# A change to a kernel

A Trainium2 kernel in raw Bass. Each change is traced through the code before it is run; then its result is given, and at the end why.

## The inputs

From the reference program:

~~~python
kernel_name = 'mk_sandwich_d1_jaxref_r8_d82a95'
~~~

The reference program's inputs, by name, type and shape:

~~~text
L0_attn_hidden_states: float32 [2, 1024, 128]
L0_attn_w_q: float32 [128, 128]
L0_attn_w_k: float32 [128, 128]
L0_attn_w_v: float32 [128, 128]
L0_attn_w_b: float32 [128, 4]
L0_attn_conv_q_w: float32 [128, 4]
L0_attn_conv_k_w: float32 [128, 4]
L0_attn_conv_v_w: float32 [128, 4]
L0_attn_fir1: float32 [128, 1]
L0_attn_fir3: float32 [128, 3]
L0_attn_fir7: float32 [128, 7]
L0_attn_fir15: float32 [128, 15]
L0_attn_fir31: float32 [128, 31]
L0_attn_gate_w1: float32 [156, 256]
L0_attn_gate_b1: float32 [256]
L0_attn_gate_w2: float32 [256, 28]
L0_attn_gate_b2: float32 [28]
L0_attn_norm_w: float32 [32]
L0_attn_w_o: float32 [128, 128]
L0_ffn_Wg: float32 [16, 128]
L0_ffn_W1: float32 [16, 128, 128]
L0_ffn_W2: float32 [16, 64, 128]
L0_ffn_Ws1: float32 [128, 256]
L0_ffn_Ws2: float32 [128, 128]
~~~

## The kernel

This version passes the check below. Parts that the changes do not touch are left out, as marked.

~~~python
import concourse.bass as bass
from concourse import mybir
from contextlib import ExitStack
import numpy as np
NB, SEQ, D = 2, 1024, 128
H, DH, C = 4, 32, 32
TILES = 4
TB = SEQ // TILES
TT = NB * TB
NCH = TB // C
G = NB * NCH
A = 4
Q = TB // A
FIRS = (31, 15, 7, 3)
MS = [(k + 3 + 3) // 4 for k in FIRS]
MX = MS[0]
NS = 7
STREAM = (4, 3, 2, 1, 0, 5, 6)
E, HE, HS = 16, 64, 128
PAIRS = E // 2
LN_EPS, L2_EPS, RMS_EPS, GATE_EPS = 1e-5, 1e-6, 1e-5, 0.02
LEVELS = 5
C_ID = 0
C_ONES = 128
C_I32 = 256
C_LOW = 288
C_UP = 320
C_LEV = 352
C_HEAD = 512
C_SEL = 512 + 1024
C_END = C_SEL + PAIRS * 128
# ... lines 32 to 48 left out
def build(nc, x_dram, w_q, w_k, w_v, w_b, conv_q, conv_k, conv_v, fir1, fir3, fir7, fir15, fir31,
          gate_w1, gate_b1, gate_w2, gate_b2, norm_w, w_o, Wg, W1, W2, Ws1, Ws2, consts, out):
    f32, bf16 = mybir.dt.float32, mybir.dt.bfloat16
    ALU, ACT, AX = mybir.AluOpType, mybir.ActivationFunctionType, mybir.AxisListType
    ctx = ExitStack()
    with ctx:
        def sb(name, shape, dt=f32):
            return ctx.enter_context(nc.sbuf_tensor(name, shape, dt))
        def sem(name):
            return ctx.enter_context(nc.semaphore(name))
        cst = sb("cst", [128, C_HEAD])
# ... lines 60 to 72 left out
        wtap = sb("wtap", [128, 3, 4, 128])
# ... lines 74 to 96 left out
        x_all = sb("x_all", [128, TILES, A, 128])
        st = sb("st", [128, A, 6])
        mv = sb("mv", [128, A, 2])
        rs = sb("rs", [128, 3, 2 * A * H])
        rnT = sb("rnT", [2 * A * H, 128])
        spare = sb("spare", [1, 1])
        xn = sb("xn", [128, A, 128])
        xnT = sb("xnT", [128, NB, 3 + TB])
        kqs = sb("kqs", [128, 2, TT])
        vF = sb("vF", [128, TT])
        vP = sb("vP", [128, TT])
        sq = sb("sq", [128, 2, TT])
        kq = sb("kq", [128, G, 2, C])
        beta = sb("beta", [128, TT])
# ... lines 111 to 114 left out
        LT = sb("LT", [128, G, C])
        X = sb("X", [128, G, C])
        XT = sb("XT", [128, G, C])
        M1 = sb("M1", [128, G, C])
# ... lines 119 to 121 left out
        S = sb("S", [128, 2, NB, DH])
# ... lines 123 to 126 left out
        SM = sb("SM", [128, NS, A, H, DH])
# ... lines 128 to 140 left out
        y1 = sb("y1", [128, A, 128])
        x1 = sb("x1", [128, A, 128])
        x2n = y1
# ... lines 144 to 153 left out
        cwT = sb("cwT", [48, TT], bf16)
        zT = oT
        PS = ctx.enter_context(nc.psum_tensor("PS", [128, 8 * 512], f32))
        def bank(i, n=1):
            return PS[:, 512 * i:512 * (i + n)]
        w_in = sem("w_in")
        w_late = sem("w_late")
# ... lines 161 to 165 left out
        toep_ready = sem("toep_ready")
        dve = sem("dve")
        poolc = sem("poolc")
        names = """xn_ready xnT_ps xnT_ready halo qkv_ps beta_ps kq_silu sq_done silu_done vP_done beta_exp
             v4_halo v4_ready ssq_ps rn_ready rnT_ps rnT_ready rnF_ps kq_ready gram_ps x_ready m1_ps m1_ready
             m2_ps T_ready ks_ps r_ready u_ps u_ready ds_ps s_ready o_ps oF_ready fir_ps fir_out vt_ps vt_out
             dt_ps dt_out mix_in stat_ready statT_ps statT_ready hid_ps hid_ready logit_ps z_ready zabs z_exp
# ... lines 173 to 197 left out
        W_IN, W_LATE = 16 * len(early), 16 * len(late)
# ... lines 199 to 245 left out
        def _(eng):
# ... lines 247 to 251 left out
            def tokens_to_features(k):
                if not isinstance(k, int):
                    eng.wait_ge(s["beta_ps"], k)
                    eng.wait_ge(s["hid_ps"], 2 * k)
                eng.activation(xnT[:, :, 0:3], xnT[:, :, TB:TB + 3], ACT.Copy).then_inc(s["halo"], 1)
                eng.wait_ge(s["xnT_ps"], k + 1)
                eng.wait_ge(s["halo"], k + 1)
                eng.activation(xnT[:, :, 3:3 + TB].rearrange("p b (q a) -> p a q b", a=A),
                               bank(0).rearrange("p (a q b) -> p a q b", a=A, b=NB), ACT.Copy).then_inc(s["xnT_ready"], 1)
            def silus(k):
                eng.wait_ge(s["qkv_ps"], k + 1)
                eng.activation(kqs[:, 0, :], bank(1), ACT.Silu)
                eng.activation(kqs[:, 1, :], bank(2), ACT.Silu).then_inc(s["kq_silu"], 1)
                eng.wait_ge(s["kq_silu"], k + 1)
                eng.activation(sq[:, :, :], kqs[:, :, :], ACT.Square).then_inc(s["sq_done"], 1)
                eng.activation(vF[:, :], bank(3), ACT.Silu).then_inc(s["silu_done"], 1)
                eng.activation(vP[:, :].rearrange("p (a q b) -> p b q a", a=A, b=NB),
                               bank(3).rearrange("p (b q a) -> p b q a", a=A, b=NB), ACT.Silu).then_inc(s["vP_done"], 1)
                eng.wait_ge(s["beta_ps"], k + 1)
                eng.activation(beta[:, :], bank(0), ACT.Tanh, scale=0.5).then_inc(s["beta_exp"], 1)
                eng.activation(v4[:, :, 0:8, :], v4[:, :, Q:Q + 8, :], ACT.Copy).then_inc(s["v4_halo"], 1)
                eng.wait_ge(s["silu_done"], k + 1)
                eng.wait_ge(s["v4_halo"], k + 1)
                for h in range(H):
                    for b in range(4):
                        t = eng.activation(v4[32 * b:32 * b + 32, h, 8:8 + Q, :],
                                           vF[32 * h:32 * h + 32, :].rearrange("p (n q a) -> p q n a", n=NB, a=4)[:, :, :, b],
                                           ACT.Copy)
                t.then_inc(s["v4_ready"], 1)
            def scan_u(k, n):
                eng.wait_ge(s["u_ps"], NCH * k + n + 1)
                eng.activation(u[:, :, :], bank(0)[:, 64:128].rearrange("p (b i) -> p b i", b=NB), ACT.Copy).then_inc(s["u_ready"], 1)
            def fir_out(k, h):
                if h == 0 and not isinstance(k, int):
                    eng.wait_ge(s["mixed"], k)
                eng.wait_ge(s["fir_ps"], 4 * k + h + 1)
                eng.activation(SM[:, 0:4, :, h, :],
                               bank((7, 3)[h % 2]).rearrange("p (s a c) -> p s a c", s=4, a=A),
                               ACT.Copy).then_inc(s["fir_out"], 1)
            def v_stream(k):
                eng.wait_ge(s["vt_ps"], k + 1)
                eng.activation(SM[:, 6, :, :, :].rearrange("p a h c -> p (a h c)"), bank(2), ACT.Copy).then_inc(s["vt_out"], 1)
            def delta_stream(k):
                eng.wait_ge(s["dt_ps"], k + 1)
                eng.activation(SM[:, 5, :, :, :].rearrange("p a h c -> p (a h c)"), bank(3), ACT.Copy).then_inc(s["dt_out"], 1)
            def gate_statistics(k):
                eng.wait_ge(s["statT_ps"], k + 1)
                eng.activation(statT.rearrange("s (b q a) -> s a q b", b=NB, a=A),
                               bank(0)[0:NS * H, :].rearrange("s (a q b) -> s a q b", a=A, b=NB),
                               ACT.Copy, scale=1.0 / DH).then_inc(s["statT_ready"], 1)
            def gate(k):
                for i in range(2):
                    eng.wait_ge(s["hid_ps"], 2 * k + i + 1)
                    eng.activation(hid[:, i, :].rearrange("p (a q b) -> p b q a", a=A, b=NB),
                                   bank(4 + i).rearrange("p (b q a) -> p b q a", a=A, b=NB), ACT.Gelu, bias=gb1[:, i:i + 1]).then_inc(s["hid_ready"], 1)
                eng.wait_ge(s["z_ready"], k + 1)
                eng.activation(za[:, :, :], z[:, :, :], ACT.Abs).then_inc(s["zabs"], 1)
                eng.wait_ge(s["zabs"], k + 1)
                eng.activation(ze[:, :, :], za[:, :, :], ACT.Exp, scale=-1.0).then_inc(s["z_exp"], 1)
                eng.wait_ge(s["z_exp"], k + 1)
                eng.activation(zl[:, :, :], ze[:, :, :], ACT.Ln, bias=one[:, :]).then_inc(s["z_ln"], 1)
            def o_features(k):
                eng.wait_ge(s["oT_ps"], k + 1)
                eng.activation(oT[:, :], bank(6), ACT.Copy).then_inc(s["oT_ready"], 1)
            def x2_features(k):
                eng.wait_ge(s["x2T_ps"], k + 1)
                eng.activation(x2T[:, :], bank(6), ACT.Copy).then_inc(s["x2T_ready"], 1)
            def router_exp(k):
                eng.wait_ge(s["re_in"], k + 1)
                eng.activation(re[:, :, :], rrep[:, :, :], ACT.Exp).then_inc(s["re_out"], 1)
            def expert(k, j):
                n = (PAIRS + 1) * k + j
                eng.wait_ge(s["gate_ps"], n + 1)
                if j >= 2:
                    eng.wait_ge(s["h_ready"], n - 1)
                eng.activation(sg[:, j % 2, :], bank(5), ACT.Silu).then_inc(s["sg_ready"], 1)
            def z_features(k):
                eng.wait_ge(s["z_ps"], (PAIRS + 1) * (k + 1))
                eng.activation(zT[:, :], bank(7), ACT.Copy).then_inc(s["zT_ready"], 1)
            def tile(one_, two):
                if two is not None:
                    gate_statistics(two)
                    gate(two)
                if one_ is not None:
                    tokens_to_features(one_)
                    silus(one_)
                if two is not None:
                    o_features(two)
                if one_ is not None:
                    for h in range(3):
                        fir_out(one_, h)
                if two is not None:
                    x2_features(two)
                    expert(two, 0)
                if one_ is not None:
                    fir_out(one_, 3)
                if two is not None:
                    router_exp(two)
                if one_ is not None:
                    v_stream(one_)
                for n in range(NCH):
                    if one_ is not None:
                        scan_u(one_, n)
                    if two is not None:
                        expert(two, n + 1)
                if two is not None:
                    z_features(two)
                if one_ is not None:
                    delta_stream(one_)
# ... lines 361 to 366 left out
        def _(eng):
            cnt = [0]
            base = [0]
            def carry_wait():
                V.memset(spare[0:1, 0:1], 0.0)
            def link(ins):
                cnt[0] += 1
                ins.then_inc(dve, 1)
                eng.wait_ge(dve, base[0] + cnt[0])
            V = nc.vector
            def bc(ap, n=G):
                return ap.unsqueeze(1).to_broadcast([128, n, 32])
            def inv_sqrt(n):
                v, y, t = rs[:, 0, 0:n], rs[:, 1, 0:n], rs[:, 2, 0:n]
                i32 = mybir.dt.int32
                link(V.tensor_scalar(y.bitcast(i32), v.bitcast(i32), 1, None, ALU.logical_shift_right))
                link(V.tensor_scalar(y.bitcast(i32), y.bitcast(i32), -1.0, float(0x5F3759DF), ALU.mult, ALU.add))
                for _ in range(3):
                    link(V.tensor_tensor(t, y, y, ALU.mult))
                    link(V.scalar_tensor_tensor(out=t, in0=t, scalar=-0.5, in1=v, op0=ALU.mult, op1=ALU.mult))
                    link(V.scalar_tensor_tensor(out=y, in0=t, scalar=1.5, in1=y, op0=ALU.add, op1=ALU.mult))
            def layer_norm(src, dst, ready=None, eps_=LN_EPS):
                for a in range(A):
                    t = V.bn_stats(st[:, a, :], src(a))
                link(t)
                carry_wait()
                for a in range(A):
                    t = V.bn_aggr(mv[:, a, :], st[:, a, :])
                link(t)
                link(V.tensor_scalar(rs[:, 0, 0:A], mv[:, :, 1], eps_, None, ALU.add))
                inv_sqrt(A)
                for a in range(A):
                    t = V.tensor_scalar(dst[:, a, :], src(a), mv[:, a, 0:1], rs[:, 1, a:a + 1],
                                        ALU.subtract, ALU.mult)
                if ready is not None:
                    t.then_inc(ready, 1)
                return t
            eng.wait_ge(w_in, W_IN)
            eng.wait_ge(init, 8)
            V.tensor_copy(identb[:, :], ident)
            V.tensor_copy(wb_rep[:, :, :], wb_raw[:, :].unsqueeze(2).to_broadcast([128, H, 32]))
# ... lines 408 to 426 left out
            def feature_groups(ap):
                return ap.rearrange("p (g i) -> p g i", g=G)
            def norm_x(k):
                xk = lambda a: x_all[:, bass.ds(k, 1), a, :].rearrange("p k d -> p (k d)")
                layer_norm(xk, xn, s["xn_ready"])
            def values_and_beta(k):
                eng.wait_ge(s["silu_done"], k + 1)
                V.transpose(vB[:, :, :], feature_groups(vF[:, :]))
                eng.wait_ge(s["beta_exp"], k + 1)
                link(V.tensor_scalar(beta[:, :], beta[:, :], 0.5, 0.5, ALU.mult, ALU.add))
                V.transpose(betaB[:, :, :], feature_groups(beta[:, :]))
            def inverse_norms(k):
                eng.wait_ge(s["ssq_ps"], k + 1)
                link(V.tensor_scalar(rs[:, 0, :], bank(1)[:, 0:2 * A * H], L2_EPS, None, ALU.add))
                inv_sqrt(2 * A * H)
                V.tensor_copy(rs[:, 2, :], rs[:, 1, :]).then_inc(s["rn_ready"], 1)
                eng.wait_ge(s["rnT_ps"], k + 1)
                V.tensor_copy(rnT[:, :], bank(1)[0:2 * A * H, 128:256]).then_inc(s["rnT_ready"], 1)
            def normalise(k):
                eng.wait_ge(s["rnF_ps"], k + 1)
                for i in range(2):
                    t = V.tensor_tensor(kq[:, :, i, :], feature_groups(kqs[:, i, :]), feature_groups(bank(1 + i)), ALU.mult)
                link(t)
                V.transpose(kB[:, :, :], kq[:, :, 0, :]).then_inc(s["kq_ready"], 1)
            def gram_out(k):
                eng.wait_ge(s["gram_ps"], k + 1)
                for f in range(2):
                    gram = bank(1 + f).rearrange("p (g w i) -> p g w i", g=G // 2, w=2)
                    gs = slice(8 * f, 8 * f + 8)
                    V.tensor_tensor(attnT[:, gs, :], gram[:, :, 1, :], bc(up, 8), ALU.mult)
                    t = V.tensor_tensor(tmpB[:, gs, :], gram[:, :, 0, :], bc(low, 8), ALU.mult)
                link(t)
                link(V.tensor_tensor(Lc[:, :, :], tmpB[:, :, :], betaB[:, :, :], ALU.mult))
                link(V.transpose(LT[:, :, :], Lc[:, :, :]))
                link(V.tensor_tensor(M1[:, :, :], Lc[:, :, :], bc(cst[:, C_LEV:C_LEV + 32]), ALU.mult))
                V.tensor_tensor(X[:, :, :], bc(eye32), M1[:, :, :], ALU.subtract).then_inc(s["x_ready"], 2)
                eng.wait_ge(s["x_ready"], 10 * k + 2)
                V.transpose(XT[:, :, :], X[:, :, :])
            def level_a(k, l):
                lev = cst[:, C_LEV + 32 * l:C_LEV + 32 * l + 32]
                for f in range(2):
                    eng.wait_ge(s["m1_ps"], 8 * k + 2 * (l - 1) + f + 1)
                    V.tensor_tensor(M1[:, 8 * f:8 * f + 8, :], bank(1 + f)[:, 0:256].rearrange("p (g i) -> p g i", g=8),
                                    bc(lev, 8), ALU.mult).then_inc(s["m1_ready"], 1)
            def level_b(k, l):
                for f in range(2):
                    gs = slice(8 * f, 8 * f + 8)
                    eng.wait_ge(s["m2_ps"], 8 * k + 2 * (l - 1) + f + 1)
                    V.tensor_tensor(X[:, gs, :], X[:, gs, :], bank(1 + f)[:, 256:512].rearrange("p (g i) -> p g i", g=8),
                                    ALU.subtract).then_inc(s["x_ready"], 1)
                    eng.wait_ge(s["x_ready"], 10 * k + 2 * l + f + 1)
                    if l < LEVELS - 1:
                        V.transpose(XT[:, gs, :], X[:, gs, :])
                    else:
                        link(V.transpose(XT[:, gs, :], X[:, gs, :]))
                        V.tensor_tensor(XT[:, gs, :], XT[:, gs, :], betaB[:, gs, :], ALU.mult).then_inc(s["T_ready"], 1)
            def scan_r(k, n):
                eng.wait_ge(s["ks_ps"], NCH * k + n + 1)
                V.tensor_tensor(r[:, :, :], vB[:, :, :].rearrange("p (b n) i -> p b n i", b=NB)[:, :, n, :],
                                bank(0)[:, 0:64].rearrange("p (b i) -> p b i", b=NB), ALU.subtract).then_inc(s["r_ready"], 1)
# ... lines 487 to 490 left out
            def stats(i):
                return V.tensor_reduce(out=stat[:, :, i, :], in_=SM[:, i, :, :, :], op=ALU.add, axis=AX.X,
                                       apply_absolute_value=True)
# ... lines 494 to 510 left out
            def delta_statistics(k):
                eng.wait_ge(s["dt_out"], k + 1)
                stats(5).then_inc(s["stat_ready"], 1)
            def logits_out(k):
                eng.wait_ge(s["logit_ps"], k + 1)
                V.tensor_tensor(z[:, :, :], bank(7)[:, 0:A * NS * H].rearrange("p (a n) -> p a n", a=A),
                                gb2[:, :, :].rearrange("p s h -> p (s h)").unsqueeze(1).to_broadcast([128, A, NS * H]), ALU.add).then_inc(s["z_ready"], 1)
            def mix(k):
                eng.wait_ge(s["z_ln"], k + 1)
                link(V.scalar_tensor_tensor(out=z[:, :, :], in0=z[:, :, :], scalar=0.0, in1=zl[:, :, :], op0=ALU.max, op1=ALU.add))
                zf = z[:, :, :].rearrange("p a (s h) -> p a s h", s=NS)
                link(V.tensor_scalar(z[:, :, :], z[:, :, :], GATE_EPS, None, ALU.add))
                link(V.tensor_reduce(out=wsum[:, :, :], in_=z[:, :, :].rearrange("p a (s h) -> p a h s", s=NS), op=ALU.add, axis=AX.X))
                link(V.reciprocal(wsum[:, :, :], wsum[:, :, :]))
                link(V.tensor_tensor(wt[:, :, :, :], zf, wsum[:, :, :].unsqueeze(2).to_broadcast([128, A, NS, H]), ALU.mult))
                def weigh(i, dst):
                    return V.tensor_tensor(dst, SM[:, i, :, :, :],
                                           wt[:, :, i, :].unsqueeze(3).to_broadcast([128, A, H, DH]), ALU.mult)
                weigh(0, acc[:, 0, :, :, :])
                link(weigh(1, prod[:, 1, :, :, :]))
                for i in range(1, NS):
                    t = V.tensor_tensor(acc[:, i % 2, :, :, :], acc[:, (i - 1) % 2, :, :, :], prod[:, i % 2, :, :, :], ALU.add)
                    if i < NS - 1:
                        t = weigh(i + 1, prod[:, (i + 1) % 2, :, :, :])
                    link(t)
                o = acc[:, (NS - 1) % 2, :, :, :]
                pr = prod[:, 0, :, :, :]
                link(V.tensor_tensor(pr, o, o, ALU.mult))
                link(V.tensor_reduce(out=ss[:, :, :], in_=pr, op=ALU.add, axis=AX.X))
                link(V.tensor_scalar(rs[:, 0, 0:A * H], ss[:, :, :].rearrange("p a h -> p (a h)"), 1.0 / DH, RMS_EPS, ALU.mult, ALU.add))
                inv_sqrt(A * H)
                V.tensor_tensor(pr, o, rs[:, 1, 0:A * H].rearrange("p (a h) -> p a h", a=A).unsqueeze(3).to_broadcast([128, A, H, DH]), ALU.mult).then_inc(s["mixed"], 1)
            def residual(k):
                eng.wait_ge(s["y_ps"], k + 1)
                link(layer_norm(lambda a: bank(4)[:, 128 * a:128 * a + 128], y1))
                link(V.tensor_tensor(x1[:, :, :], y1[:, :, :], x_all[:, bass.ds(k, 1), :, :].rearrange("p k a d -> p (k a) d"), ALU.add))
                layer_norm(lambda a: x1[:, a, :], x2n, s["x2_ready"])
            def router(k):
                eng.wait_ge(s["router_ps"], k + 1)
                link(V.tensor_copy(rl[:, :, :], bank(6)[:, 0:A * E].rearrange("p (a e) -> p a e", a=A)))
                carry_wait()
                for a in range(A):
                    t = V.max(top8[:, a, :], rl[:, a, :])
                link(t)
                V.tensor_tensor(rrep[:, :, :], rl[:, :, :], top8[:, :, 0:1].to_broadcast([128, A, E]), ALU.subtract).then_inc(s["re_in"], 1)
                V.tensor_copy(want2[:, :, 0:2], top8[:, :, 0:2])
                link(V.memset(want2[:, :, 2:8], 3.0e38))
                carry_wait()
                for a in range(A):
                    t = V.match_replace(out=cwr[:, 0, a, :], in_to_replace=want2[:, a, :], in_values=rl[:, a, :], imm_value=-3.0e38)
                link(t)
                link(V.tensor_tensor(cwr[:, 1, :, :], rl[:, :, :], cwr[:, 0, :, :], ALU.is_gt))
                eng.wait_ge(s["re_out"], k + 1)
                link(V.tensor_reduce(out=rsum[:, :], in_=re[:, :, :], op=ALU.add, axis=AX.X))
                link(V.reciprocal(rsum[:, :], rsum[:, :]))
                link(V.tensor_tensor(cw[:, :, :], re[:, :, :], cwr[:, 1, :, :], ALU.mult))
                link(V.tensor_tensor(cw[:, :, :], cw[:, :, :], rsum[:, :].unsqueeze(2).to_broadcast([128, A, E]), ALU.mult))
                link(V.tensor_copy(cw3[:, :, 0, :], cw[:, :, :]))
                link(V.tensor_tensor(cwr[:, 0, :, :], cw[:, :, :], cw3[:, :, 0, :], ALU.subtract))
                link(V.tensor_copy(cw3[:, :, 1, :], cwr[:, 0, :, :]))
                link(V.tensor_tensor(cwr[:, 1, :, :], cwr[:, 0, :, :], cw3[:, :, 1, :], ALU.subtract))
                V.tensor_copy(cw3[:, :, 2, :], cwr[:, 1, :, :]).then_inc(s["cw_ready"], 1)
                eng.wait_ge(s["cwT_ps"], k + 1)
                V.tensor_copy(cwT[:, :], bank(6)[0:48, 0:256].bitcast(bf16)).then_inc(s["cwT_ready"], 1)
            def weigh_expert(k, j):
                eng.wait_ge(s["sg_ready"], (PAIRS + 1) * k + j + 1)
                if j > 0:
                    eng.wait_ge(s["wts_ps"], PAIRS * k + j)
                    V.tensor_tensor(sc[:, j % 2, :], sg[:, j % 2, :], bank(6), ALU.mult).then_inc(s["sc_ready"], 1)
            def expert_hidden(k, j):
                n = (PAIRS + 1) * k + j
                if j > 0:
                    eng.wait_ge(s["sc_ready"], PAIRS * k + j)
                eng.wait_ge(s["up_ps"], n + 1)
                a_ = sc if j > 0 else sg
                if j >= 2:
                    carry_wait()
                    eng.wait_ge(s["z_ps"], n - 1)
                V.tensor_tensor(hT[:, j % 2, :], a_[:, j % 2, :], bank(4), ALU.mult).then_inc(s["h_ready"], 1)
            def result(k):
                eng.wait_ge(s["yo_ps"], k + 1)
                link(layer_norm(lambda a: bank(6)[:, 128 * a:128 * a + 128], y1))
                V.tensor_tensor(x_all[:, bass.ds(k, 1), :, :].rearrange("p k a d -> p (k a) d"), y1[:, :, :], x1[:, :, :], ALU.add).then_inc(s["y_ready"], 1)
            def tile(at, one_, two):
                base[0], cnt[0] = at, 0
                if one_ is not None:
                    norm_x(one_)
                if two is not None:
                    logits_out(two)
                    mix(two)
                if one_ is not None:
                    values_and_beta(one_)
                    inverse_norms(one_)
                if two is not None:
                    residual(two)
                if one_ is not None:
                    normalise(one_)
                if two is not None:
                    weigh_expert(two, 0)
                    expert_hidden(two, 0)
                    router(two)
                if one_ is not None:
                    gram_out(one_)
                    for l in range(1, LEVELS):
                        level_a(one_, l)
                        level_b(one_, l)
                for n in range(NCH):
                    if one_ is not None:
                        scan_r(one_, n)
                    if two is not None:
                        weigh_expert(two, n + 1)
                    if one_ is not None:
                        scan_s(one_, n)
                    if two is not None:
                        expert_hidden(two, n + 1)
                    if one_ is not None:
                        statistics(one_, n)
                if one_ is not None:
                    delta_out(one_)
                    delta_statistics(one_)
                if two is not None:
                    result(two)
                return cnt[0]
# ... lines 634 to 641 left out
        def _(eng):
            T = nc.tensor
            eng.wait_ge(w_in, W_IN)
            eng.wait_ge(init, 8)
            def mm(o, lhsT, rhs, start=True, stop=True):
                return T.matmul(o, lhsT, rhs, start=start, stop=stop)
# ... lines 648 to 654 left out
            def carry_wait():
                T.matmul(bank(0)[:, 448:480], identb[:, :], identb[:, 0:32], start=True, stop=True)
            def mm4(o, lhsT, rhs, start=True, stop=True):
                for h in range(H):
                    q = slice(32 * h, 32 * h + 32)
                    t = T.matmul(o[q, :], lhsT[q, :], rhs[q, :], start=start, stop=stop, tile_position=(32 * h, 32 * h))
                return t
# ... lines 662 to 665 left out
            def flat(ap):
                return ap.rearrange("p h c -> p (h c)")
            def x_transposes(k):
                eng.wait_ge(s["xn_ready"], k + 1)
                transposes(0, lambda a: xn[:, a, :]).then_inc(s["xnT_ps"], 1)
            def projections(k):
                eng.wait_ge(s["xnT_ready"], k + 1)
                if not isinstance(k, int):
                    eng.wait_ge(s["vt_out"], k)
                    eng.wait_ge(s["dt_out"], k)
                for j, i in enumerate((1, 0, 2)):
                    for tap in range(4):
                        t = mm(bank(1 + j), wtap[:, i, tap, :], xnT[:, :, tap:tap + TB], start=tap == 0, stop=tap == 3)
                t.then_inc(s["qkv_ps"], 1)
                mm(bank(0), flat(wb_rep[:, :, :]), xnT[:, :, 3:3 + TB]).then_inc(s["beta_ps"], 1)
            def square_sums(k):
                eng.wait_ge(s["sq_done"], k + 1)
                for i in range(2):
                    for a in range(A):
                        c = H * (A * i + a)
                        t = mm(bank(1)[:, c:c + H], sq[:, i, 128 * a:128 * a + 128], cst[:, C_ONES:C_ONES + 128:DH])
                t.then_inc(s["ssq_ps"], 1)
            def norm_rows(k):
                eng.wait_ge(s["rn_ready"], k + 1)
                T.transpose(bank(1)[0:2 * A * H, 128:256], rs[:, 2, :], ident).then_inc(s["rnT_ps"], 1)
                eng.wait_ge(s["vP_done"], k + 1)
                eng.wait_ge(s["rnT_ready"], k + 1)
                for i in range(2):
                    for a in range(A):
                        t = mm(bank(1 + i)[:, 128 * a:128 * a + 128], headsel[:, A * i + a, :], rnT[:, :])
                t.then_inc(s["rnF_ps"], 1)
            def grams(k):
                eng.wait_ge(s["kq_ready"], k + 1)
                carry_wait()
                for g in range(G):
                    t = mm4(PS[:, 512 + 64 * g:512 + 64 * g + 64], kq[:, g, 0, :], kq[:, g, :, :].rearrange("p w i -> p (w i)"))
                t.then_inc(s["gram_ps"], 1)
            def level_a(k, l):
                for f in range(2):
                    eng.wait_ge(s["x_ready"], 10 * k + 2 * (l - 1) + f + 1)
                    carry_wait()
                    for g in range(8):
                        t = mm4(bank(1 + f)[:, 32 * g:32 * g + 32], LT[:, 8 * f + g, :], X[:, 8 * f + g, :])
                    t.then_inc(s["m1_ps"], 1)
            def level_b(k, l):
                for f in range(2):
                    eng.wait_ge(s["m1_ready"], 8 * k + 2 * (l - 1) + f + 1)
                    carry_wait()
                    for g in range(8):
                        t = mm4(bank(1 + f)[:, 256 + 32 * g:256 + 32 * g + 32], XT[:, 8 * f + g, :], M1[:, 8 * f + g, :])
                    t.then_inc(s["m2_ps"], 1)
            def fir(k, h):
                if h == 0 and not isinstance(k, int):
                    eng.wait_ge(s["z_ready"], k)
                if h == 0:
                    eng.wait_ge(s["v4_ready"], k + 1)
                if h == 0 and isinstance(k, int):
                    eng.wait_ge(toep_ready, 1)
                if h >= 2:
                    eng.wait_ge(s["fir_out"], H * k + h - 1)
                for m in range(MX):
                    w = 128 * sum(m < x for x in MS)
                    t = mm(bank((7, 3)[h % 2])[:, 0:w], v4[:, h, 8 - m:8 - m + Q, :].rearrange("p q b -> p (q b)"),
                           toep[m][:, h, :, :, :].rearrange("p s a c -> p (s a c)"), start=m == 0, stop=m == MX - 1)
                t.then_inc(s["fir_ps"], 1)
# ... lines 731 to 756 left out
            def v_tokens(k):
                transposes(2, lambda a: vP[:, 128 * a:128 * a + 128]).then_inc(s["vt_ps"], 1)
            def delta_tokens(k):
                eng.wait_ge(s["oF_ready"], k + 1)
                transposes(3, lambda a: oF[:, 128 * a:128 * a + 128]).then_inc(s["dt_ps"], 1)
# ... lines 762 to 777 left out
            def output_projection(k):
                eng.wait_ge(s["mixed"], k + 1)
                transposes(6, lambda a: flat(prod[:, 0, a, :, :])).then_inc(s["oT_ps"], 1)
                eng.wait_ge(s["oT_ready"], k + 1)
                for a in range(A):
                    t = mm(bank(4)[:, 128 * a:128 * a + 128], oT[:, 128 * a:128 * a + 128], wo[:, :])
                t.then_inc(s["y_ps"], 1)
            def router(k):
                eng.wait_ge(s["x2_ready"], k + 1)
                transposes(6, lambda a: x2n[:, a, :]).then_inc(s["x2T_ps"], 1)
                eng.wait_ge(s["x2T_ready"], k + 1)
                for a in range(A):
                    t = mm(bank(6)[:, E * a:E * a + E], x2T[:, 128 * a:128 * a + 128], wgT[:, :])
                t.then_inc(s["router_ps"], 1)
            def router_weights(k):
                eng.wait_ge(s["cw_ready"], k + 1)
                for a in range(A):
                    t = T.transpose(bank(6)[:, 0:256].bitcast(bf16)[:, 128 * a:128 * a + 128],
                                    cw3[:, a, :, :].rearrange("p c e -> p (c e)"), identb[:, :])
                t.then_inc(s["cwT_ps"], 1)
                eng.wait_ge(s["cwT_ready"], k + 1)
            def expert_gate(k, j):
                if j > 0:
                    eng.wait_ge(s["sg_ready"], (PAIRS + 1) * k + j)
                mm(bank(5), flat(w1[:, j - 1, 1, :, :]) if j else ws1[:, HS:2 * HS], x2T[:, :]).then_inc(s["gate_ps"], 1)
            def expert_weights(k, j):
                if j > 1:
                    eng.wait_ge(s["sc_ready"], PAIRS * k + j - 1)
                mm(bank(6), selb[:, j - 1, :], cwT[:, :]).then_inc(s["wts_ps"], 1)
            def expert_up(k, j):
                if j > 0:
                    eng.wait_ge(s["h_ready"], (PAIRS + 1) * k + j)
                mm(bank(4), flat(w1[:, j - 1, 0, :, :]) if j else ws1[:, 0:HS], x2T[:, :]).then_inc(s["up_ps"], 1)
            def expert_down(k, j):
                eng.wait_ge(s["h_ready"], (PAIRS + 1) * k + j + 1)
                mm(bank(7), w2[:, j - 1, :] if j else ws2[:, :], hT[:, j % 2, :],
                   start=j == 0, stop=j == PAIRS).then_inc(s["z_ps"], 1)
            def expert_tokens(k):
                eng.wait_ge(s["zT_ready"], k + 1)
                transposes(6, lambda a: zT[:, 128 * a:128 * a + 128]).then_inc(s["yo_ps"], 1)
            def tile(one_, two):
                if two is not None:
                    hidden(two)
                    logits(two)
                if one_ is not None:
                    x_transposes(one_)
                    projections(one_)
                    square_sums(one_)
                    fir(one_, 0)
                    fir(one_, 1)
                if two is not None:
                    output_projection(two)
                if one_ is not None:
                    norm_rows(one_)
                    fir(one_, 2)
                if two is not None:
                    router(two)
                    expert_gate(two, 0)
                    expert_up(two, 0)
                if one_ is not None:
                    fir(one_, 3)
                if two is not None:
                    router_weights(two)
                if one_ is not None:
                    grams(one_)
                    for l in range(1, LEVELS):
                        level_a(one_, l)
                        level_b(one_, l)
                    eng.wait_ge(s["T_ready"], 2 * one_ + 2)
                    eng.wait_ge(s["fir_out"], H * one_ + H)
                    v_tokens(one_)
                def filler(i):
                    if two is not None and i == 0:
                        expert_weights(two, n + 1)
                        expert_gate(two, n + 1)
                    elif two is not None and i == 1:
                        expert_up(two, n + 1)
                    elif two is not None:
                        expert_down(two, n)
                for n in range(NCH):
                    if one_ is not None:
                        scan(one_, n, filler)
                    else:
                        for i in range(3):
                            filler(i)
                if two is not None:
                    expert_down(two, PAIRS)
                if one_ is not None:
                    delta_tokens(one_)
                if two is not None:
                    expert_tokens(two)
# ... lines 869 to 874 left out
LOOP_STEPS = 119
_INS = ["hidden_states", "w_q", "w_k", "w_v", "w_b", "conv_q_w", "conv_k_w", "conv_v_w", "fir1", "fir3", "fir7",
        "fir15", "fir31", "gate_w1", "gate_b1", "gate_w2", "gate_b2", "norm_w", "w_o"]
_FFN = ["Wg", "W1", "W2", "Ws1", "Ws2"]
def kernel(**inputs):
# ... lines 880 to 888 left out
    for name, a in arrays.items():
        args.append(nc.dram_tensor(name, a.shape, _mybir.dt.from_np(a.dtype), kind="ExternalInput").ap())
    out = nc.dram_tensor("out", (NB, SEQ, D), _mybir.dt.float32, kind="ExternalOutput").ap()
# ... lines 892 to 895 left out
~~~

## The check

Each version is built for the chip and then run in the instruction-level simulator with its race detector on. The run must end, and the outputs must be finite and agree with the reference within bounds. A version can fail by a data race, a semaphore race, a deadlock, NaN or inf, wrong values, a read of memory that it has not written, or a refusal by the build. The simulator fills memory that was never written with NaN and refuses most reads of bytes that still belong to an earlier tile. The race detector takes semaphore waits and drains, with what follows from them, as order. Queue order serves between TensorE's matmuls and transposes, except in the row-tile case below; on another engine it does not order a compute instruction's write after an earlier compute instruction's read, whatever the distance. It also counts as data races, when nothing orders them, two engines on one PSUM bank and 32-partition quadrant, reads included; two matmuls from different row tiles of one tiling mode into one bank and quadrant; and two Pool instructions in which different Q7 cores both read or both write the same 16 partitions, the cores being counted from each operand's start partition. A wait on an engine's compute instruction covers its earlier compute instructions. Most reads of SBUF or PSUM bytes last written under another tensor's name are refused, padding included.

## Change 1, to the kernel above

~~~diff
--- before.py
+++ after.py
@@ -154,6 +154,7 @@
         cwT = sb("cwT", [48, TT], bf16)
         zT = oT
         PS = ctx.enter_context(nc.psum_tensor("PS", [128, 8 * 512], f32))
+        LEVEL_STEPS = 4 * (LEVELS - 1)
         def bank(i, n=1):
             return PS[:, 512 * i:512 * (i + n)]
         w_in = sem("w_in")
@@ -166,7 +167,7 @@
         toep_ready = sem("toep_ready")
         dve = sem("dve")
         poolc = sem("poolc")
-        names = """xn_ready xnT_ps xnT_ready halo qkv_ps beta_ps kq_silu sq_done silu_done vP_done beta_exp
+        names = """xn_ready xnT_ps xnT_ready halo v_ps kq_ps beta_ps kq_silu sq_done silu_done vP_done beta_exp
              v4_halo v4_ready ssq_ps rn_ready rnT_ps rnT_ready rnF_ps kq_ready gram_ps x_ready m1_ps m1_ready
              m2_ps T_ready ks_ps r_ready u_ps u_ready ds_ps s_ready o_ps oF_ready fir_ps fir_out vt_ps vt_out
              dt_ps dt_out mix_in stat_ready statT_ps statT_ready hid_ps hid_ready logit_ps z_ready zabs z_exp
@@ -258,17 +259,11 @@
                 eng.wait_ge(s["halo"], k + 1)
                 eng.activation(xnT[:, :, 3:3 + TB].rearrange("p b (q a) -> p a q b", a=A),
                                bank(0).rearrange("p (a q b) -> p a q b", a=A, b=NB), ACT.Copy).then_inc(s["xnT_ready"], 1)
-            def silus(k):
-                eng.wait_ge(s["qkv_ps"], k + 1)
-                eng.activation(kqs[:, 0, :], bank(1), ACT.Silu)
-                eng.activation(kqs[:, 1, :], bank(2), ACT.Silu).then_inc(s["kq_silu"], 1)
-                eng.wait_ge(s["kq_silu"], k + 1)
-                eng.activation(sq[:, :, :], kqs[:, :, :], ACT.Square).then_inc(s["sq_done"], 1)
+            def values(k):
+                eng.wait_ge(s["v_ps"], k + 1)
                 eng.activation(vF[:, :], bank(3), ACT.Silu).then_inc(s["silu_done"], 1)
                 eng.activation(vP[:, :].rearrange("p (a q b) -> p b q a", a=A, b=NB),
                                bank(3).rearrange("p (b q a) -> p b q a", a=A, b=NB), ACT.Silu).then_inc(s["vP_done"], 1)
-                eng.wait_ge(s["beta_ps"], k + 1)
-                eng.activation(beta[:, :], bank(0), ACT.Tanh, scale=0.5).then_inc(s["beta_exp"], 1)
                 eng.activation(v4[:, :, 0:8, :], v4[:, :, Q:Q + 8, :], ACT.Copy).then_inc(s["v4_halo"], 1)
                 eng.wait_ge(s["silu_done"], k + 1)
                 eng.wait_ge(s["v4_halo"], k + 1)
@@ -278,6 +273,17 @@
                                            vF[32 * h:32 * h + 32, :].rearrange("p (n q a) -> p q n a", n=NB, a=4)[:, :, :, b],
                                            ACT.Copy)
                 t.then_inc(s["v4_ready"], 1)
+            def silus(k):
+                for i in range(2):
+                    eng.wait_ge(s["kq_ps"], 2 * k + i + 1)
+                    eng.activation(kqs[:, i, :], bank(1 + i), ACT.Silu).then_inc(s["kq_silu"], 1)
+                eng.wait_ge(s["kq_silu"], 2 * k + 2)
+                eng.activation(sq[:, :, :], kqs[:, :, :], ACT.Square).then_inc(s["sq_done"], 1)
+                eng.wait_ge(s["beta_ps"], k + 1)
+                eng.activation(beta[:, :], bank(0), ACT.Tanh, scale=0.5).then_inc(s["beta_exp"], 1)
+            def norms_back(k):
+                eng.wait_ge(s["rnT_ps"], k + 1)
+                eng.activation(rnT[:, :], bank(1)[0:2 * A * H, 128:256], ACT.Copy).then_inc(s["rnT_ready"], 1)
             def scan_u(k, n):
                 eng.wait_ge(s["u_ps"], NCH * k + n + 1)
                 eng.activation(u[:, :, :], bank(0)[:, 64:128].rearrange("p (b i) -> p b i", b=NB), ACT.Copy).then_inc(s["u_ready"], 1)
@@ -304,6 +310,7 @@
                     eng.wait_ge(s["hid_ps"], 2 * k + i + 1)
                     eng.activation(hid[:, i, :].rearrange("p (a q b) -> p b q a", a=A, b=NB),
                                    bank(4 + i).rearrange("p (b q a) -> p b q a", a=A, b=NB), ACT.Gelu, bias=gb1[:, i:i + 1]).then_inc(s["hid_ready"], 1)
+            def softplus(k):
                 eng.wait_ge(s["z_ready"], k + 1)
                 eng.activation(za[:, :, :], z[:, :, :], ACT.Abs).then_inc(s["zabs"], 1)
                 eng.wait_ge(s["zabs"], k + 1)
@@ -334,18 +341,20 @@
                     gate(two)
                 if one_ is not None:
                     tokens_to_features(one_)
+                if two is not None:
+                    softplus(two)
+                if one_ is not None:
+                    values(one_)
                     silus(one_)
+                    norms_back(one_)
                 if two is not None:
                     o_features(two)
                 if one_ is not None:
-                    for h in range(3):
+                    for h in range(H):
                         fir_out(one_, h)
                 if two is not None:
                     x2_features(two)
                     expert(two, 0)
-                if one_ is not None:
-                    fir_out(one_, 3)
-                if two is not None:
                     router_exp(two)
                 if one_ is not None:
                     v_stream(one_)
@@ -385,7 +394,7 @@
                     link(V.tensor_tensor(t, y, y, ALU.mult))
                     link(V.scalar_tensor_tensor(out=t, in0=t, scalar=-0.5, in1=v, op0=ALU.mult, op1=ALU.mult))
                     link(V.scalar_tensor_tensor(out=y, in0=t, scalar=1.5, in1=y, op0=ALU.add, op1=ALU.mult))
-            def layer_norm(src, dst, ready=None, eps_=LN_EPS):
+            def moments(src):
                 for a in range(A):
                     t = V.bn_stats(st[:, a, :], src(a))
                 link(t)
@@ -393,14 +402,16 @@
                 for a in range(A):
                     t = V.bn_aggr(mv[:, a, :], st[:, a, :])
                 link(t)
-                link(V.tensor_scalar(rs[:, 0, 0:A], mv[:, :, 1], eps_, None, ALU.add))
-                inv_sqrt(A)
+                link(V.tensor_scalar(rs[:, 0, 0:A], mv[:, :, 1], LN_EPS, None, ALU.add))
+            def scaled(src, dst):
                 for a in range(A):
                     t = V.tensor_scalar(dst[:, a, :], src(a), mv[:, a, 0:1], rs[:, 1, a:a + 1],
                                         ALU.subtract, ALU.mult)
-                if ready is not None:
-                    t.then_inc(ready, 1)
                 return t
+            def layer_norm(src, dst):
+                moments(src)
+                inv_sqrt(A)
+                return scaled(src, dst)
             eng.wait_ge(w_in, W_IN)
             eng.wait_ge(init, 8)
             V.tensor_copy(identb[:, :], ident)
@@ -428,7 +439,7 @@
                 return ap.rearrange("p (g i) -> p g i", g=G)
             def norm_x(k):
                 xk = lambda a: x_all[:, bass.ds(k, 1), a, :].rearrange("p k d -> p (k d)")
-                layer_norm(xk, xn, s["xn_ready"])
+                layer_norm(xk, xn).then_inc(s["xn_ready"], 1)
             def values_and_beta(k):
                 eng.wait_ge(s["silu_done"], k + 1)
                 V.transpose(vB[:, :, :], feature_groups(vF[:, :]))
@@ -440,8 +451,6 @@
                 link(V.tensor_scalar(rs[:, 0, :], bank(1)[:, 0:2 * A * H], L2_EPS, None, ALU.add))
                 inv_sqrt(2 * A * H)
                 V.tensor_copy(rs[:, 2, :], rs[:, 1, :]).then_inc(s["rn_ready"], 1)
-                eng.wait_ge(s["rnT_ps"], k + 1)
-                V.tensor_copy(rnT[:, :], bank(1)[0:2 * A * H, 128:256]).then_inc(s["rnT_ready"], 1)
             def normalise(k):
                 eng.wait_ge(s["rnF_ps"], k + 1)
                 for i in range(2):
@@ -462,16 +471,17 @@
                 V.tensor_tensor(X[:, :, :], bc(eye32), M1[:, :, :], ALU.subtract).then_inc(s["x_ready"], 2)
                 eng.wait_ge(s["x_ready"], 10 * k + 2)
                 V.transpose(XT[:, :, :], X[:, :, :])
-            def level_a(k, l):
-                lev = cst[:, C_LEV + 32 * l:C_LEV + 32 * l + 32]
-                for f in range(2):
-                    eng.wait_ge(s["m1_ps"], 8 * k + 2 * (l - 1) + f + 1)
-                    V.tensor_tensor(M1[:, 8 * f:8 * f + 8, :], bank(1 + f)[:, 0:256].rearrange("p (g i) -> p g i", g=8),
+            def level(k, i):
+                l, f = 1 + i // 4, i % 2
+                gs = slice(8 * f, 8 * f + 8)
+                n = 8 * k + 2 * (l - 1) + f + 1
+                if i % 4 < 2:
+                    lev = cst[:, C_LEV + 32 * l:C_LEV + 32 * l + 32]
+                    eng.wait_ge(s["m1_ps"], n)
+                    V.tensor_tensor(M1[:, gs, :], bank(1 + f)[:, 0:256].rearrange("p (g i) -> p g i", g=8),
                                     bc(lev, 8), ALU.mult).then_inc(s["m1_ready"], 1)
-            def level_b(k, l):
-                for f in range(2):
-                    gs = slice(8 * f, 8 * f + 8)
-                    eng.wait_ge(s["m2_ps"], 8 * k + 2 * (l - 1) + f + 1)
+                else:
+                    eng.wait_ge(s["m2_ps"], n)
                     V.tensor_tensor(X[:, gs, :], X[:, gs, :], bank(1 + f)[:, 256:512].rearrange("p (g i) -> p g i", g=8),
                                     ALU.subtract).then_inc(s["x_ready"], 1)
                     eng.wait_ge(s["x_ready"], 10 * k + 2 * l + f + 1)
@@ -540,11 +550,21 @@
                 link(V.tensor_scalar(rs[:, 0, 0:A * H], ss[:, :, :].rearrange("p a h -> p (a h)"), 1.0 / DH, RMS_EPS, ALU.mult, ALU.add))
                 inv_sqrt(A * H)
                 V.tensor_tensor(pr, o, rs[:, 1, 0:A * H].rearrange("p (a h) -> p a h", a=A).unsqueeze(3).to_broadcast([128, A, H, DH]), ALU.mult).then_inc(s["mixed"], 1)
-            def residual(k):
-                eng.wait_ge(s["y_ps"], k + 1)
-                link(layer_norm(lambda a: bank(4)[:, 128 * a:128 * a + 128], y1))
-                link(V.tensor_tensor(x1[:, :, :], y1[:, :, :], x_all[:, bass.ds(k, 1), :, :].rearrange("p k a d -> p (k a) d"), ALU.add))
-                layer_norm(lambda a: x1[:, a, :], x2n, s["x2_ready"])
+            def residual(k, step):
+                y = lambda a: bank(4)[:, 128 * a:128 * a + 128]
+                x = lambda a: x1[:, a, :]
+                if step == 0:
+                    eng.wait_ge(s["y_ps"], k + 1)
+                    moments(y)
+                elif step == 1 or step == 4:
+                    inv_sqrt(A)
+                elif step == 2:
+                    link(scaled(y, y1))
+                    link(V.tensor_tensor(x1[:, :, :], y1[:, :, :], x_all[:, bass.ds(k, 1), :, :].rearrange("p k a d -> p (k a) d"), ALU.add))
+                elif step == 3:
+                    moments(x)
+                else:
+                    scaled(x, x2n).then_inc(s["x2_ready"], 1)
             def router(k):
                 eng.wait_ge(s["router_ps"], k + 1)
                 link(V.tensor_copy(rl[:, :, :], bank(6)[:, 0:A * E].rearrange("p (a e) -> p a e", a=A)))
@@ -560,6 +580,7 @@
                     t = V.match_replace(out=cwr[:, 0, a, :], in_to_replace=want2[:, a, :], in_values=rl[:, a, :], imm_value=-3.0e38)
                 link(t)
                 link(V.tensor_tensor(cwr[:, 1, :, :], rl[:, :, :], cwr[:, 0, :, :], ALU.is_gt))
+            def router_shares(k):
                 eng.wait_ge(s["re_out"], k + 1)
                 link(V.tensor_reduce(out=rsum[:, :], in_=re[:, :, :], op=ALU.add, axis=AX.X))
                 link(V.reciprocal(rsum[:, :], rsum[:, :]))
@@ -570,6 +591,7 @@
                 link(V.tensor_copy(cw3[:, :, 1, :], cwr[:, 0, :, :]))
                 link(V.tensor_tensor(cwr[:, 1, :, :], cwr[:, 0, :, :], cw3[:, :, 1, :], ALU.subtract))
                 V.tensor_copy(cw3[:, :, 2, :], cwr[:, 1, :, :]).then_inc(s["cw_ready"], 1)
+            def router_rows(k):
                 eng.wait_ge(s["cwT_ps"], k + 1)
                 V.tensor_copy(cwT[:, :], bank(6)[0:48, 0:256].bitcast(bf16)).then_inc(s["cwT_ready"], 1)
             def weigh_expert(k, j):
@@ -591,6 +613,18 @@
                 eng.wait_ge(s["yo_ps"], k + 1)
                 link(layer_norm(lambda a: bank(6)[:, 128 * a:128 * a + 128], y1))
                 V.tensor_tensor(x_all[:, bass.ds(k, 1), :, :].rearrange("p k a d -> p (k a) d"), y1[:, :, :], x1[:, :, :], ALU.add).then_inc(s["y_ready"], 1)
+            def between_levels(k, i):
+                if i < 6:
+                    residual(k, i)
+                elif i == 7:
+                    router(k)
+                elif i == 8:
+                    weigh_expert(k, 0)
+                    expert_hidden(k, 0)
+                elif i == 9:
+                    router_shares(k)
+                elif i == 12:
+                    router_rows(k)
             def tile(at, one_, two):
                 base[0], cnt[0] = at, 0
                 if one_ is not None:
@@ -599,21 +633,15 @@
                     logits_out(two)
                     mix(two)
                 if one_ is not None:
+                    inverse_norms(one_)
                     values_and_beta(one_)
-                    inverse_norms(one_)
-                if two is not None:
-                    residual(two)
-                if one_ is not None:
                     normalise(one_)
-                if two is not None:
-                    weigh_expert(two, 0)
-                    expert_hidden(two, 0)
-                    router(two)
-                if one_ is not None:
                     gram_out(one_)
-                    for l in range(1, LEVELS):
-                        level_a(one_, l)
-                        level_b(one_, l)
+                for i in range(LEVEL_STEPS):
+                    if one_ is not None:
+                        level(one_, i)
+                    if two is not None:
+                        between_levels(two, i)
                 for n in range(NCH):
                     if one_ is not None:
                         scan_r(one_, n)
@@ -673,10 +701,10 @@
                 if not isinstance(k, int):
                     eng.wait_ge(s["vt_out"], k)
                     eng.wait_ge(s["dt_out"], k)
-                for j, i in enumerate((1, 0, 2)):
+                for n, i in ((3, 2), (1, 1), (2, 0)):
                     for tap in range(4):
-                        t = mm(bank(1 + j), wtap[:, i, tap, :], xnT[:, :, tap:tap + TB], start=tap == 0, stop=tap == 3)
-                t.then_inc(s["qkv_ps"], 1)
+                        t = mm(bank(n), wtap[:, i, tap, :], xnT[:, :, tap:tap + TB], start=tap == 0, stop=tap == 3)
+                    t.then_inc(s["v_ps" if n == 3 else "kq_ps"], 1)
                 mm(bank(0), flat(wb_rep[:, :, :]), xnT[:, :, 3:3 + TB]).then_inc(s["beta_ps"], 1)
             def square_sums(k):
                 eng.wait_ge(s["sq_done"], k + 1)
@@ -700,20 +728,18 @@
                 for g in range(G):
                     t = mm4(PS[:, 512 + 64 * g:512 + 64 * g + 64], kq[:, g, 0, :], kq[:, g, :, :].rearrange("p w i -> p (w i)"))
                 t.then_inc(s["gram_ps"], 1)
-            def level_a(k, l):
-                for f in range(2):
+            def level(k, i):
+                l, f = 1 + i // 4, i % 2
+                if i % 4 < 2:
                     eng.wait_ge(s["x_ready"], 10 * k + 2 * (l - 1) + f + 1)
-                    carry_wait()
-                    for g in range(8):
-                        t = mm4(bank(1 + f)[:, 32 * g:32 * g + 32], LT[:, 8 * f + g, :], X[:, 8 * f + g, :])
-                    t.then_inc(s["m1_ps"], 1)
-            def level_b(k, l):
-                for f in range(2):
+                    lhsT, rhs, at, done = LT, X, 0, "m1_ps"
+                else:
                     eng.wait_ge(s["m1_ready"], 8 * k + 2 * (l - 1) + f + 1)
-                    carry_wait()
-                    for g in range(8):
-                        t = mm4(bank(1 + f)[:, 256 + 32 * g:256 + 32 * g + 32], XT[:, 8 * f + g, :], M1[:, 8 * f + g, :])
-                    t.then_inc(s["m2_ps"], 1)
+                    lhsT, rhs, at, done = XT, M1, 256, "m2_ps"
+                carry_wait()
+                for g in range(8):
+                    t = mm4(bank(1 + f)[:, at + 32 * g:at + 32 * g + 32], lhsT[:, 8 * f + g, :], rhs[:, 8 * f + g, :])
+                t.then_inc(s[done], 1)
             def fir(k, h):
                 if h == 0 and not isinstance(k, int):
                     eng.wait_ge(s["z_ready"], k)
@@ -824,25 +850,24 @@
                     projections(one_)
                     square_sums(one_)
                     fir(one_, 0)
+                if two is not None:
+                    output_projection(two)
+                if one_ is not None:
+                    norm_rows(one_)
                     fir(one_, 1)
-                if two is not None:
-                    output_projection(two)
-                if one_ is not None:
-                    norm_rows(one_)
+                    grams(one_)
                     fir(one_, 2)
-                if two is not None:
-                    router(two)
-                    expert_gate(two, 0)
-                    expert_up(two, 0)
-                if one_ is not None:
                     fir(one_, 3)
-                if two is not None:
-                    router_weights(two)
-                if one_ is not None:
-                    grams(one_)
-                    for l in range(1, LEVELS):
-                        level_a(one_, l)
-                        level_b(one_, l)
+                for i in range(LEVEL_STEPS):
+                    if one_ is not None:
+                        level(one_, i)
+                    if two is not None and i == 6:
+                        router(two)
+                        expert_gate(two, 0)
+                        expert_up(two, 0)
+                    if two is not None and i == 11:
+                        router_weights(two)
+                if one_ is not None:
                     eng.wait_ge(s["T_ready"], 2 * one_ + 2)
                     eng.wait_ge(s["fir_out"], H * one_ + H)
                     v_tokens(one_)
~~~

### Trace

1. The diff, in order.
 - `LEVEL_STEPS = 4 * (LEVELS - 1)`, which is 16.
 - Semaphore `qkv_ps` splits into `v_ps` and `kq_ps`.
 - ScalarE: `silus` splits into `values` (bank 3, vF, vP, v4) and `silus` (banks 1, 2, kqs, sq, beta). New `norms_back` copies bank 1 to rnT. `softplus` is cut out of `gate`. The tile order is rewritten.
 - VectorE: `layer_norm` splits into `moments`, `inv_sqrt` and `scaled`. The rnT copy is removed. `level` replaces `level_a`/`level_b`. `residual` is split into steps and `router` into three parts. `between_levels` interleaves them, and the tile order changes.
 - TensorE: projections run in the order v, k, q. `level` merges the two level functions. `output_projection`, `norm_rows`, the firs, `grams` and the router parts move.

2. Projections and their readers. The loop `for n, i in ((3, 2), (1, 1), (2, 0))` writes bank 3 and increments `v_ps`, then banks 1 and 2, with `kq_ps` after each. For k=0, `silus` waits for `kq_ps` at 1 and then 2; for k=1, at 3 and 4. ScalarE reads bank 1 while TensorE may still write bank 2. Those are different banks, so no collision arises. The `Square` waits for `kq_silu` at 2k+2, matching the two increments per tile. `square_sums` overwrites bank 1 only after `sq_done`, which follows both Silu reads. This closes.

3. Bank 3 under the earlier `grams` and firs. Can `fir(one_, 1)` write bank 3 while ScalarE still reads it for vP? `norm_rows` waits for `vP_done` before it, and `fir(0)` already waited for `v4_ready`, which is later on ScalarE. Firs 2 and 3 still wait for `fir_out` at 4k+1 and 4k+2. Closed by those waits.

4. The rnT copy now on ScalarE: `eng.activation(rnT[:, :], bank(1)[0:2 * A * H, 128:256], ACT.Copy)`. ScalarE may read PSUM and write SBUF, so the operand is legal. It writes 32 partitions by 128 columns, all of rnT. It waits for `rnT_ps` at k+1, and the previous tile's matmul reads of rnT precede that transpose on TensorE. TensorE waits for `rnT_ready` before touching bank 1 again. As data this closes; where the call sits in the order is the next question.

5. Tile 0, with only `one_`. ScalarE runs tokens, values, silus, norms_back. TensorE runs x_transposes, projections, square_sums, fir 0, norm_rows. VectorE runs norm_x, then inverse_norms, which waits for `ssq_ps` and increments `rn_ready`. TensorE's transpose then raises `rnT_ps` to 1, ScalarE raises `rnT_ready` to 1, and `normalise` follows. In the prologue nothing waits in a circle. `grams` puts its dummy matmul in bank 0 after `kq_ready`; `values_and_beta` waited for `beta_exp` before that, so the Tanh read of bank 0 is over.

6. A tile with both parts, first with one_=1 and two=0. The driving lines are left out, but each engine's `tile(one_, two)` tests both arguments separately, and the non-integer-k waits such as `eng.wait_ge(s["vt_out"], k)` and `eng.wait_ge(s["z_ready"], k)` belong to the overlapped body.
 ScalarE's list is: gate_statistics(0), gate(0), tokens(1), softplus(0), values(1), silus(1), norms_back(1), o_features(0).
 TensorE's list is: hidden(0), logits(0), x_transposes(1), projections(1), square_sums(1), fir(1,0), output_projection(0), norm_rows(1).
 Question: does `norms_back` standing ahead of `o_features` agree with TensorE's order?

7. TensorE, `output_projection(0)`: waits `mixed` ≥ 1, transposes into bank 6, increments `oT_ps`, then `eng.wait_ge(s["oT_ready"], k + 1)`, that is oT_ready ≥ 1. The only printed increment of `oT_ready` is in ScalarE's `o_features(0)`.
 ScalarE stands before that call in `norms_back(1)`: `eng.wait_ge(s["rnT_ps"], k + 1)`, that is rnT_ps ≥ 2. Tile 0 left it at 1. The second increment comes from `norm_rows(1)`: `T.transpose(bank(1)[0:2 * A * H, 128:256], ...).then_inc(s["rnT_ps"], 1)`. TensorE reaches that only after its `oT_ready` wait.
 So TensorE waits for ScalarE's `o_features`, which is queued behind a ScalarE wait for TensorE's later `norm_rows`. Each engine runs its own stream in program order, and a blocked wait stops what follows. TensorE's reorder window, as the Trainium skill's TensorE page states, only pulls weight loads ahead and keeps matmuls in order, so it cannot bring the transpose forward. The cycle closes on every schedule. In the old code the rnT copy sat on VectorE, so ScalarE could reach `o_features` without `rnT_ps`.

8. Could `oT_ready` already be 1 then? Tile 0 has two=None and never calls `o_features`. The count is 0. The hang stands.

9. Remaining interleaving. TensorE at i=11 calls `router_weights(0)`, which ends with `eng.wait_ge(s["cwT_ready"], k + 1)`. VectorE increments `cwT_ready` in `router_rows`, called at i=12 after `level(1, 12)`. There l=4, f=0, and it waits for `m1_ps` at 8+6+1 = 15. TensorE has given 8 in tile 0 plus six at i=0,1,4,5,8,9, so 14; the fifteenth comes from its own level 12, behind the `cwT_ready` wait. This is a second cycle, also certain, later in the same tile.

10. Earlier hand-overs, briefly. `x2_ready` at VectorE i=5 precedes TensorE's `router` at i=6. `router_ps` serves VectorE i=7. `sg_ready` at i=8 follows `gate_ps`. `re_out` at i=9 follows `re_in` from i=7. Those agree.

11. VectorE reuse of st, mv and rs. `norm_x` reads mv and rs at its end without a link, but `mix` issues many linked waits on `dve` before `moments(y)` rewrites them, and in tile 0 `inverse_norms` first writes rs row 0, which the scaling does not read, then links before writing row 1. rs row 2, read by TensorE, is untouched by `residual`. No race shows.

12. Weighing. Nothing printed shows a race or bad read in tile 0 or before the first wait cycle. The `rnT_ps`/`oT_ready` cycle in the first overlapped tile comes first and holds on every schedule; the `cwT_ready`/`m1_ps` cycle lies behind it. The forecast is a deadlock.

Verdict before the run: it deadlocks (chance of passing: 2 in 100).

### Result

The version deadlocked.

~~~text
DeadlockException: Deadlock detected!
simulate(): machine quiescent with 28 timeline(s) still parked — deadlock:
  core 0 I-1056: parked on SemWait { wait: SyncWait { sync_type: semaphore, id: 128, ant_name: Some("rnF_ps"), wait_mode: sem_ge_reg, wait_value: None, wait_reg: Some("DVE_tmp_995") }, receive_overhead_ns: 7 }
  core 0 I-165: parked on SemWait { wait: SyncWait { sync_type: semaphore, id: 147, ant_name: Some("vt_out"), wait_mode: sem_ge_reg, wait_value: None, wait_reg: Some("Pool_tmp_162") }, receive_overhead_ns: 35 }
  core 0 I-3079: parked on SemWait { wait: SyncWait { sync_type: semaphore, id: 163, ant_name: Some("oT_ready"), wait_mode: sem_ge_reg, wait_value: None, wait_reg: Some("PE_PE___fori_2999_i_snap_3002") }, receive_overhead_ns: 29 }
[cut]
~~~

## Trying a fix

Step 7 names it: PE parked on `oT_ready` and DVE on `rnF_ps` match ScalarE held in `norms_back` before `o_features`; the message is cut. Putting `o_features` first breaks that cycle. Step 9's `cwT_ready`/`m1_ps` cycle needs `router_rows` at step 11, before VectorE's level 12.

~~~diff
--- before.py
+++ after.py
@@ -347,8 +347,8 @@
                     values(one_)
                     silus(one_)
+                if two is not None:
+                    o_features(two)
+                if one_ is not None:
                     norms_back(one_)
-                if two is not None:
-                    o_features(two)
-                if one_ is not None:
                     for h in range(H):
                         fir_out(one_, h)
@@ -624,5 +624,5 @@
                 elif i == 9:
                     router_shares(k)
-                elif i == 12:
+                elif i == 11:
                     router_rows(k)
             def tile(at, one_, two):
~~~

ScalarE now serves `oT_ps` before `rnT_ps`, as TensorE produces them, and VectorE copies cwT right after its level 11, before TensorE's level 12 is needed. No count changes. `inv_sqrt` does write rs row 2 in `residual`, but `normalise` has by then waited for `rnF_ps`, which follows TensorE's read. The remaining risk is a race in left-out lines, hidden so far by the deadlock; the printed hand-overs agree. Chance of passing: 88 in 100.

The patched version passed the check.

The run confirms that both wait cycles are gone without a new fault; the patched version was not run on a chip. Neither hunk was tested alone. The patch cures and changes no count. "needs `router_rows` at step 11" is too strong: calling `router_weights` at `i == 12`, after TensorE's level 12, would break that cycle too. VectorE now waits for `cwT_ps` before its level 12, whose TensorE matmuls stand behind `router_weights` anyway.

## Why change 1 failed

The rule comes from the code and the chip pages: each engine has its own in-order stream, and the increment that a wait needs must not stand behind that wait, directly or through another engine. Before the change the rnT copy stood on VectorE, and `router_weights` ended before TensorE's levels began, with VectorE's cwT copy ahead of its own levels.

A chip would hang too (not run): the Trainium skill's page on debugging hangs lists an unsatisfiable set of semaphore waits as a cause.

The trace in hindsight. One sentence of step 11 is false: `residual` does touch rs row 2, because its `inv_sqrt(A)` uses `rs[:, 2, 0:n]` as the scratch `t`. No race follows, for the reason that the forecast of the try gives. Steps 7 and 8 decided it and hold. The second cycle in step 9 recounts correctly. The failing run stopped before it, so no run shows it; the patched version lacks it, through the second hunk. Steps 6 and 8 took the tile pairing, one_=1 with two=0 and tile 0 alone, from left-out driver lines; the loop register in the parked PE wait fits an overlapped loop body.

To carry over. When an instruction and its wait move to another engine or to another place in a stream, list each affected engine's waits and increments in program order, and check that no new wait stands ahead of an increment the producing engine needs before it can produce. Do the same for a wait whose producer is now called between numbered steps.
